# A change to a kernel

A Trainium2 kernel in raw Bass. Each change is traced through the code before it is run; then its result is given, and at the end why.

## The inputs

From the reference program:

~~~python
kernel_name = 'mk_flamingo_gated_d1_seqx_r4_45ef9e'
~~~

The reference program's inputs, by name, type and shape:

~~~text
x: float32 [4, 512, 512]
ctx_1024: float32 [4, 512, 256]
g_xattn: float32 [1]
g_ffn: float32 [1]
L0_xattn_in_proj_w: float32 [512, 256]
L0_xattn_conv_w: float32 [512, 1, 4]
L0_xattn_conv_b: float32 [512]
L0_xattn_x_proj_w: float32 [48, 512]
L0_xattn_dt_proj_w: float32 [512, 16]
L0_xattn_dt_proj_b: float32 [512]
L0_xattn_A_log: float32 [512, 16]
L0_xattn_D: float32 [512]
L0_ffn_w1: float32 [2048, 512]
L0_ffn_w2: float32 [2048, 512]
L0_ffn_w3: float32 [512, 2048]
~~~

## The kernel

This version passes the check below. Parts that the changes do not touch are left out, as marked.

~~~python
from contextlib import ExitStack
import concourse.bass as bass
from concourse import mybir
from concourse.alu_op_type import AluOpType as ALU
ACT = mybir.ActivationFunctionType
AX = mybir.AxisListType
F32 = mybir.dt.float32
BF16 = mybir.dt.bfloat16
F8 = mybir.dt.float8e4
F16 = mybir.dt.float16
P = 128
NB, L, DM = 4, 512, 512
DC = 256
NS, RANK = 16, 16
NE = DM // P
KC = DC // P
FF = 2048
KF = FF // P
NCH = FF // 512
TAPS = 4
WCOLS = DM * FF // P
GN = 2
STEPS = NS // GN
PER = NE * STEPS
ALL = NB * PER
NH = 6
LEAD = 4
MAGIC = 12582912.0
MAGIC16 = 1536.0
FRONT = {1: -1, 2: 8, 3: 17}
TOTAL = 19
PAIR = {2: 25, 3: 37, 4: 49, 5: 64, 6: 87, 7: 99}
ROWS = RANK + 2 * NS
WC = 2048
NW = 3 * WCOLS // WC
SPLIT = (2, 3)
HALF = L // 2
END = 13
SLOTS = ALL - LEAD + 1
TILE = (38, 44, 50, 56, 70, 76, 82, 88, 94, 100, 106, 112, 118, 124, 130, 136)
def tile_slot(i):
    return TILE[i]
BY_VECTOR = (14, 16, 25, 45, 49, 53, 62, 67, 68, 73, 77)
def c_by_vector(k):
    return k in BY_VECTOR
def split(k):
    return k // PER in SPLIT
# ... lines 48 to 56 left out
    def now(self):
        return self.sem, self.n
    def of(self, mark):
        return self.sem, self.at[mark] if self.known else self.at.get(mark, self.step)
def build(nc, book, x, ctx_t, in_w, xp_w, dt_w, weights, consts, out):
    u_dram = nc.dram_tensor("u_scratch", [NB, P, NE, L], F32).ap()
    xd_dram = nc.dram_tensor("xd_scratch", [NB, ROWS, L], F32).ap()
    with ExitStack() as ctx:
        def sb(name, shape, dt=F32):
            return ctx.enter_context(nc.sbuf_tensor(name, shape, dt))
        def sem(name):
            return ctx.enter_context(nc.semaphore(name))
        def line(name):
            return Line(sem("s_" + name), book, name)
        def loads(name):
            return Line(sem("d_" + name), book, name, 16)
# ... lines 73 to 85 left out
        dbank = [ctx.enter_context(nc.psum_tensor(f"da{i}", [P, GN, L], F32)) for i in range(2)]
        bank_y, bank_a, bank_b, bank_t = [ctx.enter_context(nc.psum_tensor(f"bank_{n}", [P, 512], F32))
# ... lines 88 to 157 left out
        PV, PA, PG = line("prep_vector"), line("prep_scalar"), line("prep_pool")
        FV, FA, FP = line("front_vector"), line("front_scalar"), line("front_tensor")
        GV, GA, GP = line("softplus_vector"), line("softplus_scalar"), line("dt_proj_tensor")
        HA = line("state_scalar")
        CV = line("vector_products")
        BV, BP = line("first_products"), line("first_rows_of_b")
        ZV, ZA, ZG, ZP = line("z_vector"), line("z_scalar"), line("z_pool"), line("z_tensor")
        WV, WA, WP = line("weight_vector"), line("weight_scalar"), line("weight_tensor")
        YV, YA = line("y_vector"), line("y_scalar")
        MV, MA, MP, MG = line("mlp_vector"), line("mlp_scalar"), line("mlp_tensor"), line("mlp_pool")
# ... lines 168 to 170 left out
        def where(k):
            return k // PER, k // STEPS % NE, k % STEPS
# ... lines 173 to 175 left out
        def quarters(of):
            return of.rearrange("p (n t) -> p n t", n=4)
        def flat(of):
            return of.rearrange("p a b -> p (a b)")
# ... lines 180 to 263 left out
        def dt_scalar(act, g):
            act.wait_ge(*GP.of(("dt", g)))
            ins = act.activation(dt2[g % 4], dt_bank(g)[:, :], ACT.Softplus)
            if g:
                GA.did(ins)
                ins = act.activation(dt_bank(g)[:, :], dt_bank(g)[:, :], ACT.Softplus)
            GA.did(ins, ("dt", g))
        def du_vector(v, g):
            v.wait_ge(*GA.of(("dt", g)))
            if g >= NE:
                v.wait_ge(*d_u[g // 2 % 2].of(g // 2))
                v.wait_ge(s_m1, m1_done(STEPS * (g - 3) - 1))
            GV.did(v.tensor_tensor(du2[g % 4], dt_bank(g)[:, :] if g else dt2[0], u2[g % 4], ALU.mult), ("du", g))
# ... lines 277 to 331 left out
            if 0 <= e < NE and (k - FRONT[b]) % 2 == 0:
                v.wait_ge(*FA.of(("th", b, e)))
                if e % 2 == 0 and b > 1:
                    v.wait_ge(*d_uw[e // 2].of(b - 1))
                FV.did(v.scalar_tensor_tensor(out=u_s[:, e, :], in0=conv_bank(e)[:, :], scalar=1.0, in1=vbuf[e % 2],
                                              op0=ALU.add, op1=ALU.mult), ("u", b, e))
        def front_tensor(pe, b, k):
            e, odd = (k - FRONT[b]) // 2, (k - FRONT[b]) % 2
            if 0 <= e < NE and not odd:
                if e == 0:
                    pe.wait_ge(*d_ctx[b % 2].of(b))
                if b == 1 and e == 1:
                    pe.wait_ge(*GV.of(("du", 2)))
                    pe.wait_ge(*BV.of(2))
                elif e >= 2:
                    pe.wait_ge(*FV.of(("u", b, e - 2)))
                elif b > 1:
                    pe.wait_ge(*FV.of(("u", b - 1, e + 2)))
                in_proj(pe, b, e, in_bank(b, e))
            if 0 <= e < NE and odd:
                conv_tensor(pe, b, e)
            if 0 <= e - 1 < NE and odd:
                x_proj(pe, b, e - 1)
        def row_statistics(v, i):
            b, t = i // NE, i % NE
            if t == 0:
                if b == 0:
                    v.wait_ge(*d_x.of(0))
                else:
                    v.wait_ge(*d_stage[(1, 2, 0)[b - 1]].of(("x", b)))
            rows = (xin[:, t, :], *(stage[n][:, t * L:(t + 1) * L] for n in (1, 2, 0)))[b]
            ZV.did(v.bn_stats(xbn[:, i % 4, :], rows), ("rows", i))
            if i:
                v.wait_ge(*ZV.of(("rows", i - 1)))
                ZV.did(v.bn_aggr(xmv[:, i - 1, :], xbn[:, (i - 1) % 4, :]))
            if i == 15:
                v.wait_ge(*ZV.of(("rows", i)))
                ZV.did(v.bn_aggr(xmv[:, i, :], xbn[:, i % 4, :]), "rows")
        def variance_scalar(act):
            act.wait_ge(*ZV.of("rows"))
            act.wait_ge(*PV.of("consts"))
            ZA.did(act.activation(rstd_h, xmv[:, :, 1], ACT.Identity, bias=eps), "var")
        def z_scales(act, b):
            n = slice(NE * b, NE * (b + 1))
            if b == 0:
                act.wait_ge(*ZG.of("rstd"))
                act.activation(rstd_h, rstd, ACT.Copy, scale=0.5)
            for i in range(NE * b, NE * (b + 1)):
                ins = act.activation(zmr[:, i:i + 1], xmv[:, i, 0:1], ACT.Copy, scale=rstd[:, i:i + 1])
            ZA.did(ins)
            act.wait_ge(*ZA.now())
            act.activation(zbias[:, n], zmr[:, n], ACT.Copy, scale=-1.0)
            ZA.did(act.activation(zbias_h[:, n], zmr[:, n], ACT.Copy, scale=-0.5), ("scales", b))
        def z_slot(i):
            return (26, 28, 30, 31, 36, 43, 48, 55, 69, 75, 81, 86, 98, 105, 111, 117)[i]
        def z_turn_slot(i):
            return (27, 29, 31, 32, 38, 44, 50, 56, 70, 76, 82, 88, 100, 106, 112, 119)[i]
        def z_turned_by(i):
            return i - NE if i < NE * (NB - 1) else i - NE + 1
        def z_turned_in(i):
            return i + NE if i < 2 * NE else i + NE - 1 if 2 * NE < i < 3 * NE + 1 else None
        def z_parts(i):
            b, q = i // NE, i % NE
            if b not in SPLIT:
                return [(slice(0, L), i, xin[:, q, :])]
            h, p = q // 2, q % 2
            return [(slice(HALF * j, HALF * (j + 1)), NE * b + 2 * p + j,
                     xin[:, 2 * p + j, HALF * h:HALF * (h + 1)]) for j in range(2)]
        def z_at(i):
            return xr if i < NE else gbuf[:, i % NE, :]
        def z_scalar(act, i):
            b, q = i // NE, i % NE
            if i == 0:
                act.wait_ge(*GV.of(("du", NE + 1)))
            elif b == 0:
                act.wait_ge(*ZP.of(("zt", i - 1)))
            else:
                if q == 0:
                    act.wait_ge(*d_x.of(b))
                act.wait_ge(*MA.of(("xr", i - NE)))
                if i == NE:
                    act.wait_ge(*GV.of(("du", NE)))
                else:
                    act.wait_ge(*MV.of(("g", z_turned_by(i) - 1, NCH - 1)))
            act.wait_ge(*ZA.of(("scales", b)))
            for part, n, rows in z_parts(i):
                act.activation(z_at(i)[:, part], rows, ACT.Identity, bias=zbias[:, n:n + 1], scale=rstd[:, n:n + 1])
                ins = act.activation((bank_a if b else bank_b)[:, part], rows, ACT.Tanh,
                                     bias=zbias_h[:, n:n + 1], scale=rstd_h[:, n:n + 1])
            ZA.did(ins, ("z", i))
        def z_vector(v, i):
            v.wait_ge(*ZA.of(("z", i)))
            ZV.did(v.scalar_tensor_tensor(out=z_at(i), in0=(bank_a if i >= NE else bank_b)[:, :], scalar=1.0,
                                          in1=z_at(i), op0=ALU.add, op1=ALU.mult), ("zz", i))
        def z_turn_tensor(pe, i):
            b, q = i // NE, i % NE
            pe.wait_ge(*ZV.of(("zz", i)))
            if i == 0:
                pe.wait_ge(*FA.of(("xd", NB - 1)))
            elif b == 0:
                pe.wait_ge(*YV.of(("p", i - 1)))
            else:
                pe.wait_ge(*MA.of(("xqT", z_turned_by(i))))
            for c in range(NE):
                mm = pe.transpose(bank_t[:, c * P:(c + 1) * P], z_at(i)[:, c * P:(c + 1) * P], ident[:, :])
            ZP.did(mm, ("zt", i))
        def z_turn_scalar(act, i):
            act.wait_ge(*ZP.of(("zt", i)))
            if i == NE:
                act.wait_ge(*WV.of("gx"))
            ZA.did(act.activation(gbuf[:, i % NE, :], bank_t[:, :], ACT.Identity, scale=gx_h), ("gT", i))
        def columns(of, q):
            return of[:, :, q * P:(q + 1) * P]
# ... lines 445 to 456 left out
        def gate(v, g):
            b, q = g // NE, g % NE
            v.wait_ge(s_sum, STEPS * (g + 1))
            v.wait_ge(*ZA.of(("gT", g)))
            YV.did(v.tensor_tensor(bank_y[:, :], bank_y[:, :], gbuf[:, q, :], ALU.mult))
            if b in SPLIT:
                h, p = q // 2, q % 2
                if p == 0:
                    for t in (2 * h, 2 * h + 1):
                        v.wait_ge(*d_out[t].of(NE * (b - 2) + t))
                v.wait_ge(*YV.now())
                to, rows = [of[:, 2 * h:2 * h + 2, 2 * p * P:2 * (p + 1) * P].rearrange("p c (j d) -> p j c d", j=2)
                            for of in (x2[b % 2], xin)]
                YV.did(v.tensor_tensor(to, bank_y[:, :].rearrange("p (j c d) -> p j c d", j=2, c=2), rows, ALU.add),
                       ("y", g))
                return
            if g == NE:
                v.wait_ge(*WA.of(("sign", NW - 1)))
            v.wait_ge(*YV.now())
            YV.did(v.tensor_tensor(columns(x2[b % 2], q), by_rows(bank_y[:, :]), columns(xin, q), ALU.add), ("y", g))
# ... lines 477 to 547 left out
        def m1_done(k):
            return k - 1
        def times_b(g_, k):
            b, q, s = where(k)
            g = k // STEPS
            if k >= NH:
                g_.wait_ge(s_sum, k - NH + 1)
            if s == 0 or k == 2:
                g_.wait_ge(*GV.of(("du", g)))
            if split(k):
                b, h, q, n = where_split(k)
                t = slice(HALF * h, HALF * (h + 1))
                if h == 0 and q == 0:
                    g_.wait_ge(*d_bb[n // GN].of(b))
                    g_.wait_ge(*d_bb[n // GN + 1].of(b))
                ins = g_.tensor_tensor(quarters(flat(hh[k % NH])),
                                       du2[g % 4][:, HALF * (q % 2):HALF * (q % 2 + 1)].unsqueeze(1).to_broadcast(
                                           [P, 4, HALF]), bb[:, n:n + 4, t], ALU.mult)
            else:
                if q == (1 if b == 0 and s < 2 else 0):
                    g_.wait_ge(*d_bb[s].of(b))
                ins = g_.tensor_tensor(hh[k % NH][:, :, :], du2[g % 4].unsqueeze(1).to_broadcast([P, GN, L]),
                                       bb[:, s * GN:(s + 1) * GN, :], ALU.mult)
            ins.then_inc(s_m1, 1)
        def exp(act, k, parts=(0, 1)):
            b, q, s = where(k)
            g = k // STEPS
            if 0 in parts:
                if k < 2:
                    act.wait_ge(*PV.of("zeros"))
                elif c_by_vector(k - 2):
                    act.wait_ge(*CV.of(k - 2))
                    if split(k - 2) and where_split(k - 2)[1] == 0:
                        act.wait_ge(*HA.of(k - 2))
                else:
                    act.wait_ge(s_scan, k - 1)
                if k == 0:
                    act.wait_ge(*PV.of("a_neg"))
                if s == 0 and g < NE:
                    act.wait_ge(*GA.of(("dt", g)))
            if split(k):
                b, h, q, n = where_split(k)
                da = quarters(flat(dbank[k % 2]))
                if 0 in parts and (k % PER < 2 or h == 0 and c_by_vector(k - 2)):
                    act.activation(da[:, :, 0], zero4[:, :], ACT.Copy)
                first = 1 - h
                for j in [2 * part + i for part in parts for i in range(2)]:
                    ins = act.activation(da[:, j, first:HALF],
                                         dt2[g % 4][:, HALF * (q % 2) + first:HALF * (q % 2 + 1)], ACT.Exp,
                                         scale=a_neg[:, q, n + j:n + j + 1])
            else:
                if 0 in parts and c_by_vector(k - 2):
                    act.activation(dbank[k % 2][:, :, 0], heads[:, :], ACT.Copy)
                for j in parts:
                    ins = act.activation(dbank[k % 2][:, j, 1:L], dt2[g % 4][:, 1:L], ACT.Exp,
                                         scale=a_neg[:, q, s * GN + j:s * GN + j + 1])
            if 1 in parts:
                ins.then_inc(s_exp, 1)
# ... lines 606 to 653 left out
        def times_c(g_, k):
            b, q, s = where(k)
            g_.wait_ge(s_scan, k + 1)
            if split(k):
                b, h, q, n = where_split(k)
                t = slice(HALF * h, HALF * (h + 1))
                if h == 0:
                    g_.wait_ge(*HA.of(k))
                    if q == 0:
                        g_.wait_ge(*d_cc[n // GN].of(b))
                        g_.wait_ge(*d_cc[n // GN + 1].of(b))
                ins = g_.tensor_tensor(quarters(flat(hh[k % NH])), quarters(flat(hh[k % NH])), cc[:, n:n + 4, t],
                                       ALU.mult)
            else:
                if q == 0:
                    g_.wait_ge(*d_cc[s].of(b))
                ins = g_.tensor_tensor(hh[k % NH][:, :, :], hh[k % NH][:, :, :], cc[:, s * GN:(s + 1) * GN, :],
                                       ALU.mult)
            ins.then_inc(s_m2, 1)
# ... lines 673 to 712 left out
        LAST = NB * NE - 1
# ... lines 714 to 755 left out
        def cfac_pool(g_, i, n):
            t = i % NE
            g_.wait_ge(*MA.of(("v1", i)))
            MG.did(g_.tensor_tensor(cfac[:, t:t + n], v1[:, t:t + n], nhalf[:, 0:n], ALU.pow), ("cfac", i))
# ... lines 760 to 898 left out
        def peak_vector(v, i, half):
            v.wait_ge(*MV.of(("h", i, 2 * half + 1)))
            MV.did(v.tensor_reduce(amh[:, half:half + 1], h_at(i)[:, 2 * half:2 * half + 2, :].rearrange(
                "p a b -> p (a b)"), AX.X, ALU.max, apply_absolute_value=True), ("peak", i, half))
        def v2_at(i):
            return ssv[:, 2:3] if at_end(i) else ssv[:, 1:2]
        def scales_vector(v, i, part):
            t = i % NE
            if part == 0:
                v.wait_ge(*MV.of(("peak", i, NCH - 1 if at_end(i) else 1)))
                if at_end(i):
                    MV.did(v.tensor_scalar(am1, amh[:, 0:1], amh[:, 1:2], amh[:, 2:3], ALU.max, ALU.max))
                else:
                    MV.did(v.tensor_scalar(am1, amh[:, 0:1], amh[:, 1:2], None, ALU.max))
                v.wait_ge(*MV.now())
                MV.did(v.reciprocal(ram1, am1))
            if part == 1:
                v.wait_ge(*MG.of(("rh", i)))
                v.wait_ge(*MV.now())
                MV.did(v.tensor_scalar(rk_most, rh, kk[:, t:t + 1], 127e5, ALU.mult, ALU.mult))
                MV.did(v.tensor_scalar(rk_am, rh, kk[:, t:t + 1], am1, ALU.mult, ALU.mult))
                v.wait_ge(*MV.now())
                MV.did(v.tensor_scalar(csh, ram1, 127.0, rk_most, ALU.mult, ALU.min), ("csh", i))
                MV.did(v.tensor_scalar(fin[i % 2], rk_am, 1e-5, g3d, ALU.max, ALU.mult), ("fin", i))
                v.wait_ge(*MV.now())
        def hq_scalar(act, i, half):
            if half == 0:
                act.wait_ge(*MV.of(("csh", i)))
            h = h_at(i)[:, 2 * half:2 * half + 2, :].rearrange("p a b -> p (a b)")
            MA.did(act.activation(h16_at(i, half), h, ACT.Identity, bias=magic16, scale=csh), ("hq", i, half))
        def rh_pool(g_, i):
            g_.wait_ge(*MA.of(("v2", i)))
            MG.did(g_.tensor_tensor(rh, v2_at(i), nhalf[:, 0:1], ALU.pow), ("rh", i))
# ... lines 932 to 943 left out
        def ht_tensor(pe, i, r):
            if i == LAST:
                pe.wait_ge(*(MA if r < 2 else MG).of(("hq", i, r)))
                if r == 0:
                    pe.wait_ge(*turned_by(i - 1, 0).of(("hqT", i - 1, 0)))
                elif r == 1:
                    pe.wait_ge(*MA.of(("xqT", i)))
                elif r == 2:
                    pe.wait_ge(*turned_by(i - 1, 1).of(("hqT", i - 1, 1)))
                else:
                    pe.wait_ge(*MA.of(("th", i, 3)))
            else:
                pe.wait_ge(*(MG if at_end(i) or i == END - 1 and r else MA).of(("hq", i, r)))
                if i >= END:
                    pe.wait_ge(*turned_by(i - 1, r).of(("hqT", i - 1, r)))
                elif i == END - 1:
                    if r:
                        pe.wait_ge(s_scan, ALL)
                    else:
                        pe.wait_ge(*MA.of(("xqT", i + 1)))
                elif r:
                    pe.wait_ge(*MA.of(("hqT", i, 0)))
                elif i == NE - 1:
                    pe.wait_ge(*MV.of(("out", i - 1)))
                elif z_turned_in(i + 1) is not None:
                    pe.wait_ge(*ZA.of(("gT", z_turned_in(i + 1))))
                else:
                    pe.wait_ge(*MA.of(("xqT", i + 1)))
            n, rows = hq_part(i, r)
            for j in range(n):
                mm = pe.transpose(half_words(bank_h(i, r))[:, j * P:(j + 1) * P], rows[:, j * P:(j + 1) * P], ident16[:, :])
            MP.did(mm, ("hT", i, r))
# ... lines 976 to 981 left out
        def hqt_scalar(act, i, r):
            act.wait_ge(*MP.of(("hT", i, r)))
            if r == 0 and i:
                act.wait_ge(*MP.of(("o", i - 1)))
            to, rows = hqt_part(i, r)
            MA.did(act.activation(to, rows, ACT.Identity, bias=nmagic16), ("hqT", i, r))
# ... lines 988 to 1013 left out
        TILES = range(NB * NE)
        TURNS = [(0, NE, PER), (NE, NE, 2 * PER), (2 * NE, 2, 2 * PER + 16), (2 * NE + 2, 2, 3 * PER),
# ... lines 1016 to 1018 left out
        with nc.Block() as block:
# ... lines 1020 to 1126 left out
                            elif i == 4:
                                sp.wait_ge(*FP.of(("in", NB - 1, NE - 1)))
                            elif i == 6:
                                sp.wait_ge(*FP.of(("conv", NB - 1, NE - 1)))
                            elif i == 7:
                                sp.wait_ge(*FV.of(("u", NB - 1, NE - 1)))
                            else:
                                sp.wait_ge(*WA.of(("sign", before)))
                            load_stage(round_stage(i), weight_part(i), ("round", i))
                    for b in range(1, NB):
                        for s in range(STEPS):
                            if k == last_use(b - 1, s) - LEAD + 1:
                                load_bb(b, s)
                            if k == last_use(b - 1, s) + 1:
                                load_cc(b, s)
                        if k == PER * b + 1:
                            sp.wait_ge(*x_done(NE * b - 1))
                            d_x.did(sp.dma_start(xin[:, :, :], x_rows(b)), b)
                    for i in range(END - 1):
                        if k == turned(i) + 3:
                            store_out(i)
                for i in range(END - 1, NB * NE):
                    store_out(i)
                for t in range(NE):
                    sp.wait_ge(*d_out[t].of(NE * (NB - 1) + t))
            @block.gpsimd
            def _(g_):
                for e in range(NE):
                    g_.memset(xpad0[e][:, 0:3], 0.0)
                for i in range(2):
                    ins = g_.memset(xpad[i][:, 0:3], 0.0)
                PG.did(ins, "xpad")
                g_.memset(xdt[:, :], 1.0)
                PG.did(g_.memset(xd[:, :], 1.0), "ones_row")
                PG.did(g_.memset(ident[:, :], 0.0))
                g_.wait_ge(*PG.now())
                PG.did(g_.affine_select(out=ident[:, :], in_=ident[:, :], compare_op=ALU.not_equal, fill=1.0,
                                        base=0, pattern=[[-1, P]], channel_multiplier=1), "ident")
                PG.did(g_.memset(ones[:, :], 1.0), "ones")
                for k in range(2, LEAD):
                    times_b(g_, k)
                for k in range(0, 38):
                    for first, n, done in TURNS:
                        if k == done + 4:
                            cfac_pool(g_, first, n)
                    if k < ALL and not c_by_vector(k):
                        times_c(g_, k)
                    if k + LEAD < ALL:
                        times_b(g_, k + LEAD)
                    if k == 10:
                        g_.wait_ge(*ZA.of("var"))
                        g_.wait_ge(*PV.of("consts"))
                        ZG.did(g_.tensor_tensor(rstd, rstd_h, nhalf, ALU.pow), "rstd")
                for k in range(38, 80):
                    if k < ALL and not c_by_vector(k):
                        times_c(g_, k)
                    for i in range(END):
                        if k == tile_slot(i) + 7:
                            rh_pool(g_, i)
                    if k + LEAD < ALL:
                        times_b(g_, k + LEAD)
                    for first, n, done in TURNS:
                        if k == done + 4:
                            cfac_pool(g_, first, n)
                for k in range(80, SLOTS):
                    for i in range(END):
                        if k == tile_slot(i) + 7:
                            rh_pool(g_, i)
                    if k < ALL and not c_by_vector(k):
                        times_c(g_, k)
                    for first, n, done in TURNS:
                        if k == done + 4:
                            cfac_pool(g_, first, n)
                    if k + LEAD < ALL:
                        times_b(g_, k + LEAD)
                times_c(g_, 125)
                rh_pool(g_, 12)
                times_c(g_, 126)
                times_c(g_, 127)
                hq_pool(g_, 12, 1)
                cfac_pool(g_, 14, 1)
                cfac_pool(g_, 15, 1)
                rh_pool(g_, 13)
                hq_pool(g_, 13, 0)
                hq_pool(g_, 13, 1)
                rh_pool(g_, 14)
                hq_pool(g_, 14, 0)
                hq_pool(g_, 14, 1)
                rh_pool(g_, 15)
                hq_last(g_, MG, 15, 2)
                hq_last(g_, MG, 15, 3)
            @block.scalar
            def _(act):
                act.wait_ge(*d_const.of("all"))
                PA.did(act.activation(a_neg, a_neg, ACT.Exp), "a")
                PA.did(act.activation(gates, gates, ACT.Tanh), "gates")
                act.preload_act_table_set("silu_and_others")
                first_front_scalar(act)
                act.preload_act_table_set("softplus")
                x_dbl_scalar(act, 0)
                dt_scalar(act, 0)
                exp(act, 0)
                exp(act, 1)
                dt_scalar(act, 1)
                dt_scalar(act, 2)
                dt_scalar(act, 3)
                exp(act, 2)
                exp(act, 3)
                for k in range(0, 38):
                    if k + LEAD - 2 < ALL:
                        keep_state(act, k + LEAD - 2)
                    for i in range(NW):
                        if k == round_slot(i) and rounded_by_scalar(i):
                            weight_round_scalar(act, i)
                    if k + LEAD < ALL:
                        exp(act, k + LEAD)
                    if k % STEPS == 0 and 0 < k <= PER:
                        y_keep(act, k // STEPS - 1)
                    for first, n, done in TURNS:
                        if k == done + 3:
                            center_scalar(act, first, n)
                    for b in (1, 2, 3):
                        front_scalar(act, b, k)
                    if k == 9:
                        variance_scalar(act)
                    for i in range(NW):
                        if k == sign_slot(i):
                            weight_sign(act, i)
                    for b in (1, 2, 3):
                        if k == FRONT[b] + 9:
                            x_dbl_scalar(act, b)
                    for n in PAIR:
                        if k == PAIR[n]:
                            dt_scalar(act, 2 * n)
                            dt_scalar(act, 2 * n + 1)
                    for i in range(END + 1):
                        if k == tile_slot(i) - 2:
                            xr_scalar(act, i)
                    for b in range(NB):
                        if k == (13, 34, 66, 94)[b]:
                            z_scales(act, b)
                    for i in TILES:
                        if k == z_slot(i):
                            z_scalar(act, i)
                    for i in range(END + 1):
                        if k == tile_slot(i) - 1:
                            xqt_scalar(act, i)
                    for first, n, done in TURNS:
                        if k == done + 5:
                            rows_scalar(act, first, min(n, END - first))
                            if first + n > END:
                                rows_scalar(act, END, 1)
                    for i in range(0, NW, 2):
                        if k == sum_slot(i):
                            weight_sum(act, i)
                for k in range(38, 80):
                    for i in range(END):
                        c = k - tile_slot(i) - 1
                        if 0 <= c < NCH:
                            tanh_scalar(act, i, c)
                    if k + LEAD - 2 < ALL:
                        keep_state(act, k + LEAD - 2)
                    for i in range(END - 1):
                        if k == tile_slot(i) + 9:
                            hqt_scalar(act, i, 1)
                    if k + LEAD < ALL:
                        exp(act, k + LEAD)
                    for i in range(END - 1):
                        if k == tile_slot(i) + 8:
                            hqt_scalar(act, i, 0)
                    for first, n, done in TURNS:
                        if k == done + 3:
                            center_scalar(act, first, n)
                    for i in range(END + 1):
                        if k == tile_slot(i) - 2:
                            xr_scalar(act, i)
                    for n in PAIR:
                        if k == PAIR[n]:
                            dt_scalar(act, 2 * n)
                            dt_scalar(act, 2 * n + 1)
                    for i in range(END):
                        if k == tile_slot(i) + 7:
                            hq_scalar(act, i, 0)
                            hq_scalar(act, i, 1)
                    for i in range(END):
                        if k == tile_slot(i) + 2 or k == tile_slot(i) + 4:
                            square_scalar(act, i, k - tile_slot(i) - 1)
                    for b in range(NB):
                        if k == (13, 34, 66, 94)[b]:
                            z_scales(act, b)
                    for i in TILES:
                        if i >= NE and k == z_turn_slot(i):
                            z_turn_scalar(act, i)
                    for i in range(END + 1):
                        if k == tile_slot(i) - 1:
                            xqt_scalar(act, i)
                    for i in TILES:
                        if k == z_slot(i):
                            z_scalar(act, i)
                    for first, n, done in TURNS:
                        if k == done + 5:
                            rows_scalar(act, first, min(n, END - first))
                            if first + n > END:
                                rows_scalar(act, END, 1)
                for k in range(80, SLOTS):
                    for first, n, done in TURNS:
                        if k == done + 3:
                            center_scalar(act, first, n)
                    for i in range(END):
                        c = k - tile_slot(i) - 1
                        if 0 <= c < NCH:
                            tanh_scalar(act, i, c)
                    if k + LEAD < ALL:
                        exp(act, k + LEAD)
                    if k + LEAD - 2 < ALL:
                        keep_state(act, k + LEAD - 2)
                    for i in range(END + 1):
                        if k == tile_slot(i) - 2:
                            xr_scalar(act, i)
                    for n in PAIR:
                        if k == PAIR[n]:
                            dt_scalar(act, 2 * n)
                            dt_scalar(act, 2 * n + 1)
                    for i in range(END):
                        if k == tile_slot(i) + 7:
                            hq_scalar(act, i, 0)
                            hq_scalar(act, i, 1)
                    for i in range(END - 1):
                        if k == tile_slot(i) + 9:
                            hqt_scalar(act, i, 1)
                    for i in range(END - 1):
                        if k == tile_slot(i) + 8:
                            hqt_scalar(act, i, 0)
                    for first, n, done in TURNS:
                        if k == done + 5:
                            rows_scalar(act, first, min(n, END - first))
                            if first + n > END:
                                rows_scalar(act, END, 1)
                    for i in range(END):
                        if k == tile_slot(i) + 2 or k == tile_slot(i) + 4:
                            square_scalar(act, i, k - tile_slot(i) - 1)
                    for i in range(END + 1):
                        if k == tile_slot(i) - 1:
                            xqt_scalar(act, i)
                    for i in TILES:
                        if k == z_slot(i):
                            z_scalar(act, i)
                    for i in TILES:
                        if i >= NE and k == z_turn_slot(i):
                            z_turn_scalar(act, i)
                    for b in range(NB):
                        if k == (13, 34, 66, 94)[b]:
                            z_scales(act, b)
                act.preload_act_table_set("silu_and_others")
                tanh_scalar(act, 13, 0)
                hq_scalar(act, 12, 0)
                tanh_scalar(act, 13, 1)
                hqt_scalar(act, 12, 0)
                tanh_scalar(act, 13, 2)
                center_scalar(act, 14, 1)
                center_scalar(act, 15, 1)
                rows_scalar(act, 14, 1)
                xr_scalar(act, 14)
                tanh_scalar(act, 13, 3)
                xqt_scalar(act, 14)
                square_end(act, 13, 1)
                square_end(act, 13, 2)
                square_end(act, 13, 3)
                tanh_scalar(act, 14, 0)
                tanh_scalar(act, 14, 1)
                hqt_scalar(act, 13, 0)
                xr_scalar(act, 15)
                rows_scalar(act, 15, 1)
                tanh_scalar(act, 14, 2)
                xqt_scalar(act, 15)
                hqt_scalar(act, 13, 1)
                tanh_scalar(act, 14, 3)
                square_end(act, 14, 1)
                square_end(act, 14, 2)
                square_end(act, 14, 3)
                tanh_scalar(act, 15, 0)
                tanh_scalar(act, 15, 1)
                tanh_scalar(act, 15, 2)
                square_end(act, 15, 1)
                hqt_scalar(act, 14, 0)
                tanh_scalar(act, 15, 3)
                square_end(act, 15, 2)
                square_end(act, 15, 3)
# ... lines 1415 to 1419 left out
            def _(pe):
                pe.wait_ge(*PV.of("spare"))
                warm(pe, 2, bank_y)
                pe.wait_ge(*d_w[0].of("all"))
                for e in range(NE):
                    if e == 1:
                        pe.wait_ge(*d_w[1].of("all"))
                    if e >= 2:
                        pe.wait_ge(*FA.of(("ev", 0, e - 2)))
                    in_proj(pe, 0, e, (bank_a, bank_b)[e % 2])
                pe.wait_ge(*d_in.of("all"))
                for e in range(NE):
                    if e == 0:
                        front_tensor(pe, 1, FRONT[1])
                    if e == 2:
                        warm(pe, 1, bank_b)
                    x_proj(pe, 0, e)
                dt_proj(pe, 0)
                for n in range(2 * GN):
                    spread_tensor(pe, n)
                for g in range(1, NE):
                    dt_proj(pe, g)
                for k in range(0, 38):
                    for i in range(END + 1):
                        if k == tile_slot(i) - 1:
                            xt_tensor(pe, i)
                    if 0 <= k - 1 < ALL:
                        sums(pe, k - 1)
                    for n in PAIR:
                        if k == PAIR[n]:
                            dt_proj(pe, 2 * n)
                            dt_proj(pe, 2 * n + 1)
                    for b in (1, 2, 3):
                        front_tensor(pe, b, k)
                    if k == TOTAL:
                        pe.wait_ge(*PG.of("ones"))
                        weight_total(pe)
                    for i in TILES:
                        if k == z_turn_slot(i):
                            z_turn_tensor(pe, i)
                for k in range(38, 80):
                    if 0 <= k - 1 < ALL:
                        sums(pe, k - 1)
                    for i in range(END + 1):
                        if k == tile_slot(i) - 1:
                            xt_tensor(pe, i)
                    for i in range(END - 1):
                        if k == tile_slot(i) + 9:
                            ht_tensor(pe, i, 1)
                    for i in range(END - 1):
                        if k == tile_slot(i) + 10:
                            out_tensor(pe, i, (0, 1))
                    for i in TILES:
                        if k == z_turn_slot(i):
                            z_turn_tensor(pe, i)
                    for i in range(END - 1):
                        if k == tile_slot(i) + 8:
                            ht_tensor(pe, i, 0)
                    for n in PAIR:
                        if k == PAIR[n]:
                            dt_proj(pe, 2 * n)
                            dt_proj(pe, 2 * n + 1)
                    for i in range(END + 1):
                        c = k - tile_slot(i)
                        if 0 <= c < NCH:
                            a_tensor(pe, i, c)
                    for i in range(END - 1):
                        if k == tile_slot(i) + 10:
                            out_tensor(pe, i, (2, 3))
                    for i in range(END + 1):
                        c = k - tile_slot(i)
                        if 0 <= c < NCH:
                            b_tensor(pe, i, c)
                for k in range(80, SLOTS):
                    if 0 <= k - 1 < ALL:
                        sums(pe, k - 1)
                    for n in PAIR:
                        if k == PAIR[n]:
                            dt_proj(pe, 2 * n)
                            dt_proj(pe, 2 * n + 1)
                    for i in range(END - 1):
                        if k == tile_slot(i) + 9:
                            ht_tensor(pe, i, 1)
                    for i in range(END - 1):
                        if k == tile_slot(i) + 8:
                            ht_tensor(pe, i, 0)
                    for i in range(END - 1):
                        if k == tile_slot(i) + 10:
                            out_tensor(pe, i, (0, 1))
                    for i in range(END + 1):
                        if k == tile_slot(i) - 1:
                            xt_tensor(pe, i)
                    for i in TILES:
                        if k == z_turn_slot(i):
                            z_turn_tensor(pe, i)
                    for i in range(END + 1):
                        c = k - tile_slot(i)
                        if 0 <= c < NCH:
                            a_tensor(pe, i, c)
                    for i in range(END - 1):
                        if k == tile_slot(i) + 10:
                            out_tensor(pe, i, (2, 3))
                    for i in range(END + 1):
                        c = k - tile_slot(i)
                        if 0 <= c < NCH:
                            b_tensor(pe, i, c)
                sums(pe, 125)
                sums(pe, 124)
                ab_tensor(pe, 13, 1)
                sums(pe, 126)
                sums(pe, 127)
                ht_tensor(pe, 12, 0)
                ab_tensor(pe, 13, 2)
                ab_tensor(pe, 13, 3)
                ht_tensor(pe, 12, 1)
                out_tensor(pe, 12, (0, 1))
                xt_tensor(pe, 14)
                out_tensor(pe, 12, (2, 3))
                ab_tensor(pe, 14, 0)
                ab_tensor(pe, 14, 1)
                ht_tensor(pe, 13, 0)
                ab_tensor(pe, 14, 2)
                xt_tensor(pe, 15)
                ht_tensor(pe, 13, 1)
                ab_tensor(pe, 14, 3)
                ab_tensor(pe, 15, 0)
                ab_tensor(pe, 15, 1)
                out_tensor(pe, 13)
                ab_tensor(pe, 15, 2)
                ht_tensor(pe, 14, 0)
                ab_tensor(pe, 15, 3)
                ht_tensor(pe, 14, 1)
                out_tensor(pe, 14)
                ht_tensor(pe, 15, 2)
                ht_tensor(pe, 15, 0)
                ht_tensor(pe, 15, 1)
                ht_tensor(pe, 15, 3)
                out_tensor(pe, 15, (0, 2, 1, 3))
            @block.vector
            def _(v):
                PV.did(v.memset(spare[:, :], 0.5), "spare")
# ... lines 1561 to 1585 left out
                        PV.did(v.tensor_scalar(diag_w[:, e, j, :], ident[:, :], cw[:, e, j:j + 1], None, ALU.mult),
                               "diag_w")
                first_front_vector(v)
                for n in range(2 * GN):
                    at = RANK + n
                    PV.did(v.tensor_copy(pick[:, n, :], ident[:, at:at + 1].to_broadcast([P, P])), "pick")
                for e in (2, 3):
                    for j in range(TAPS):
                        PV.did(v.tensor_scalar(diag_w[:, e, j, :], ident[:, :], cw[:, e, j:j + 1], None, ALU.mult),
                               "diag_w")
                du_vector(v, 0)
                for k in range(2):
                    first_products(v, GN * k)
                    first_products(v, GN * k + 1)
                    scan(v, k)
                for g in range(1, NE):
                    du_vector(v, g)
                scan(v, 2)
                for k in range(0, 38):
                    if k + LEAD - 1 < ALL:
                        scan(v, k + LEAD - 1)
                    if k + LEAD - 1 < ALL and c_by_vector(k + LEAD - 1):
                        times_c_vector(v, k + LEAD - 1)
                    for i in range(16):
                        if k == 1 + i // 3:
                            row_statistics(v, i)
                    for b in (1, 2, 3):
                        front_vector(v, b, k)
                    for first, n, done in TURNS:
                        if k == done + 2:
                            for i in range(first, first + n):
                                stats_vector(v, i)
                            for i in range(first, first + n):
                                aggr_vector(v, i)
                    for i in range(NW):
                        if k == round_slot(i) and not rounded_by_scalar(i):
                            weight_round(v, i, k + LEAD)
                    for i in range(NE):
                        if k == z_turn_slot(i):
                            y_first(v, i)
                    for i in TILES:
                        if k == z_slot(i):
                            z_vector(v, i)
                    for first, n, done in TURNS:
                        if k == done + 3:
                            rows_vector(v, first, n)
                    if k == TOTAL:
                        weight_mean(v)
                    for i in range(1, NW, 2):
                        if k == sum_slot(i):
                            weight_sum_vector(v, i)
                    for n in PAIR:
                        if k == PAIR[n]:
                            du_vector(v, 2 * n)
                            du_vector(v, 2 * n + 1)
                for k in range(38, 80):
                    for i in range(END):
                        if k == tile_slot(i) + 7:
                            scales_vector(v, i, 1)
                    for i in range(END):
                        c = k - tile_slot(i) - 1
                        if 0 <= c < NCH:
                            gated_vector(v, i, c)
                    if k % STEPS == 0 and PER < k <= ALL:
                        gate(v, k // STEPS - 1)
                    if k + LEAD - 1 < ALL:
                        scan(v, k + LEAD - 1)
                    if k + LEAD - 1 < ALL and c_by_vector(k + LEAD - 1):
                        times_c_vector(v, k + LEAD - 1)
                    for first, n, done in TURNS:
                        if k == done + 3:
                            rows_vector(v, first, n)
                    for i in range(END):
                        if k == tile_slot(i) + 5:
                            scales_vector(v, i, 0)
                    for first, n, done in TURNS:
                        if k == done + 2:
                            for i in range(first, first + n):
                                stats_vector(v, i)
                            for i in range(first, first + n):
                                aggr_vector(v, i)
                    for i in range(END):
                        if k == tile_slot(i) + 4:
                            peak_vector(v, i, 1)
                    for i in range(END - 1):
                        if k == tile_slot(i) + 10:
                            out_vector(v, i)
                    for i in TILES:
                        if k == z_slot(i):
                            z_vector(v, i)
                    for n in PAIR:
                        if k == PAIR[n]:
                            du_vector(v, 2 * n)
                            du_vector(v, 2 * n + 1)
                    for i in range(END):
                        if k == tile_slot(i) + 2:
                            peak_vector(v, i, 0)
                for k in range(80, SLOTS):
                    for i in range(END):
                        if k == tile_slot(i) + 7:
                            scales_vector(v, i, 1)
                    if k % STEPS == 0 and PER < k <= ALL:
                        gate(v, k // STEPS - 1)
                    for first, n, done in TURNS:
                        if k == done + 2:
                            for i in range(first, first + n):
                                stats_vector(v, i)
                            for i in range(first, first + n):
                                aggr_vector(v, i)
                    for i in range(END):
                        c = k - tile_slot(i) - 1
                        if 0 <= c < NCH:
                            gated_vector(v, i, c)
                    if k + LEAD - 1 < ALL:
                        scan(v, k + LEAD - 1)
                    for i in range(END):
                        if k == tile_slot(i) + 5:
                            scales_vector(v, i, 0)
                    for first, n, done in TURNS:
                        if k == done + 3:
                            rows_vector(v, first, n)
                    for i in range(END):
                        if k == tile_slot(i) + 4:
                            peak_vector(v, i, 1)
                    for i in range(END):
                        if k == tile_slot(i) + 2:
                            peak_vector(v, i, 0)
                    for i in range(END - 1):
                        if k == tile_slot(i) + 10:
                            out_vector(v, i)
                    for i in TILES:
                        if k == z_slot(i):
                            z_vector(v, i)
                    for n in PAIR:
                        if k == PAIR[n]:
                            du_vector(v, 2 * n)
                            du_vector(v, 2 * n + 1)
                    if k + LEAD - 1 < ALL and c_by_vector(k + LEAD - 1):
                        times_c_vector(v, k + LEAD - 1)
                scales_vector(v, 12, 1)
                gated_vector(v, 13, 0)
                gated_vector(v, 13, 1)
                gate(v, 15)
                stats_vector(v, 14)
                aggr_vector(v, 14)
                gated_vector(v, 13, 2)
                stats_vector(v, 15)
                aggr_vector(v, 15)
                rows_vector(v, 14, 1)
                hqt_vector(v, 12, 1)
                peak_end(v, 13, 1)
                gated_vector(v, 13, 3)
                peak_end(v, 13, 2)
                peak_end(v, 13, 3)
                scales_vector(v, 13, 0)
                scales_vector(v, 13, 1)
# ... lines 1742 to 1767 left out
def kernel(**inputs):
# ... lines 1769 to 1771 left out
    def blocks(a, n):
        return np.ascontiguousarray(a.reshape(n, P, -1).transpose(1, 0, 2).reshape(P, -1))
# ... lines 1774 to 1792 left out
    for known in (False, True):
        book["known"] = known
        nc = bacc.Bacc("TRN2", target_bir_lowering=False, num_devices=1)
        args = [nc.dram_tensor(n, list(a.shape), F32, kind="ExternalInput").ap() for n, a in arrays.items()]
        out = nc.dram_tensor("out", [NB, L, DM], F32, kind="ExternalOutput").ap()
# ... lines 1798 to 1801 left out
~~~

## The check

Each version is built for the chip and then run in the instruction-level simulator with its race detector on. The run must end, and the outputs must be finite and agree with the reference within bounds. A version can fail by a data race, a semaphore race, a deadlock, NaN or inf, wrong values, a read of memory that it has not written, or a refusal by the build. The simulator fills memory that was never written with NaN and refuses most reads of bytes that still belong to an earlier tile.

## Change 1, to the kernel above

~~~diff
--- before.py
+++ after.py
@@ -385,7 +385,7 @@
         def z_slot(i):
             return (26, 28, 30, 31, 36, 43, 48, 55, 69, 75, 81, 86, 98, 105, 111, 117)[i]
         def z_turn_slot(i):
-            return (27, 29, 31, 32, 38, 44, 50, 56, 70, 76, 82, 88, 100, 106, 112, 119)[i]
+            return (27, 29, 31, 32, 38, 44, 50, 56, 70, 76, 82, 88, 100, 106, 112, 118)[i]
         def z_turned_by(i):
             return i - NE if i < NE * (NB - 1) else i - NE + 1
         def z_turned_in(i):
@@ -1180,8 +1180,8 @@
                 for k in range(38, 80):
                     if k < ALL and not c_by_vector(k):
                         times_c(g_, k)
-                    for i in range(END):
-                        if k == tile_slot(i) + 7:
+                    for i in range(END - 1):
+                        if k == tile_slot(i) + 5:
                             rh_pool(g_, i)
                     if k + LEAD < ALL:
                         times_b(g_, k + LEAD)
@@ -1189,8 +1189,8 @@
                         if k == done + 4:
                             cfac_pool(g_, first, n)
                 for k in range(80, SLOTS):
-                    for i in range(END):
-                        if k == tile_slot(i) + 7:
+                    for i in range(END - 1):
+                        if k == tile_slot(i) + 5:
                             rh_pool(g_, i)
                     if k < ALL and not c_by_vector(k):
                         times_c(g_, k)
@@ -1292,7 +1292,7 @@
                     if k + LEAD < ALL:
                         exp(act, k + LEAD)
                     for i in range(END - 1):
-                        if k == tile_slot(i) + 8:
+                        if k == tile_slot(i) + 7:
                             hqt_scalar(act, i, 0)
                     for first, n, done in TURNS:
                         if k == done + 3:
@@ -1304,8 +1304,8 @@
                         if k == PAIR[n]:
                             dt_scalar(act, 2 * n)
                             dt_scalar(act, 2 * n + 1)
-                    for i in range(END):
-                        if k == tile_slot(i) + 7:
+                    for i in range(END - 1):
+                        if k == tile_slot(i) + 6:
                             hq_scalar(act, i, 0)
                             hq_scalar(act, i, 1)
                     for i in range(END):
@@ -1347,15 +1347,15 @@
                         if k == PAIR[n]:
                             dt_scalar(act, 2 * n)
                             dt_scalar(act, 2 * n + 1)
-                    for i in range(END):
-                        if k == tile_slot(i) + 7:
+                    for i in range(END - 1):
+                        if k == tile_slot(i) + 6:
                             hq_scalar(act, i, 0)
                             hq_scalar(act, i, 1)
                     for i in range(END - 1):
                         if k == tile_slot(i) + 9:
                             hqt_scalar(act, i, 1)
                     for i in range(END - 1):
-                        if k == tile_slot(i) + 8:
+                        if k == tile_slot(i) + 7:
                             hqt_scalar(act, i, 0)
                     for first, n, done in TURNS:
                         if k == done + 5:
@@ -1473,7 +1473,7 @@
                         if k == z_turn_slot(i):
                             z_turn_tensor(pe, i)
                     for i in range(END - 1):
-                        if k == tile_slot(i) + 8:
+                        if k == tile_slot(i) + 7:
                             ht_tensor(pe, i, 0)
                     for n in PAIR:
                         if k == PAIR[n]:
@@ -1501,7 +1501,7 @@
                         if k == tile_slot(i) + 9:
                             ht_tensor(pe, i, 1)
                     for i in range(END - 1):
-                        if k == tile_slot(i) + 8:
+                        if k == tile_slot(i) + 7:
                             ht_tensor(pe, i, 0)
                     for i in range(END - 1):
                         if k == tile_slot(i) + 10:
@@ -1639,8 +1639,8 @@
                             du_vector(v, 2 * n)
                             du_vector(v, 2 * n + 1)
                 for k in range(38, 80):
-                    for i in range(END):
-                        if k == tile_slot(i) + 7:
+                    for i in range(END - 1):
+                        if k == tile_slot(i) + 6:
                             scales_vector(v, i, 1)
                     for i in range(END):
                         c = k - tile_slot(i) - 1
@@ -1681,8 +1681,8 @@
                         if k == tile_slot(i) + 2:
                             peak_vector(v, i, 0)
                 for k in range(80, SLOTS):
-                    for i in range(END):
-                        if k == tile_slot(i) + 7:
+                    for i in range(END - 1):
+                        if k == tile_slot(i) + 6:
                             scales_vector(v, i, 1)
                     if k % STEPS == 0 and PER < k <= ALL:
                         gate(v, k // STEPS - 1)
~~~

### Trace

1. Hunks in diff order.
 - `z_turn_slot`: entry 15 goes from 119 to 118. It places z_turn_tensor(15) (bank_t) and z_turn_scalar(15) (gbuf[:, 3]).
 - Pool, both loops: `rh_pool` goes from slot +7 to +5 and the range from END to END - 1. It touches rh, v2_at and MG.
 - Scalar 38..79: hqt(i,0) goes from +8 to +7. hq(i,0) and hq(i,1) go from +7 to +6, range END - 1. Touches the h16 halves, csh and MA.
 - Scalar 80..124: the same two moves.
 - Tensor, both loops: ht_tensor(i,0) goes from +8 to +7 (bank_h(i,0), MP).
 - Vector, both loops: scales_vector(i,1) goes from +7 to +6, range END - 1 (rh, rk_most, rk_am, csh, fin, MV).

2. Does the range cut lose tile 12? END = 13, so END - 1 keeps tiles 0..11. SLOTS = 128 - 4 + 1 = 125, so the last k is 124. Tile 12 has slot 118; the old +7 gave 125, never reached. The new +5 or +6 would give 123 or 124 and double the tail calls, and the cut prevents that. The tail still has rh_pool(12), scales_vector(12,1) and hq_scalar(12,0). scales_vector(12,0) remains at 123. Each call occurs once.

3. Loop boundary 79/80. Tile 4 (70): rh 75, scales and hq 76, ht and hqt 77, ht(4,1) 79. Tile 5 (76): rh 81, scales and hq 82, ht and hqt 83. Both loops carry the same offsets, so nothing is dropped or repeated.

4. Does `rh_pool` at +5 get its input? It waits on `MA.of(("v2", i))`. square_scalar is called at +2 and +4; the last is c = 3, at slot +4. mean_square is partly unseen, but its final call precedes +5. Tile 11: the squares end at scalar slot 116, rh at pool 117. In the 80 loop rh is the first pool item of its slot. Scalar 116 runs exp(120), which needs scan results issued no later than vector 115 or 116. The scans need times_b issued by earlier pool slots, since times_b(k + 4) leads by four. The gated products of c = 3 are at vector slot 116. None needs pool 117, so no cycle.

5. Is rh, or csh, overwritten too soon? Chain: scales part 1 of i-1 reads rh and publishes csh(i-1); hq(i-1) waits on csh(i-1); v2(i) is a later scalar increment; rh_pool(i) waits on v2(i). For csh, part 1 of i waits on rh(i), behind v2(i), behind hq(i-1). ScalarE is strict FIFO by the Trainium skill's PSUM page, and these are completion semaphores. Inside part 1 the `v.wait_ge(*MV.now())` lines cover the vector's own read-after-write. Both close.

6. fin[i % 2] is now written at slot(i) + 6. The previous user is tile i-2, whose out_vector is at slot(i-2) + 10, at latest slot(i) - 2 for gaps of six. It precedes on the vector queue. kk: turn (4,4,64) updates at 69, tile 4 reads at 76. Turn (8,2,80) updates at 85, when tile 5 has read at 82. rows_vector is partly unseen; the visible order only becomes looser.

7. Vector at +6 waits for pool +5, and scalar hq at +6 waits for vector +6. Tile 0: rh at pool 43, after times_c(43) (needs scan 43, issued at vector 40). Scales at vector 44 is the first item of the slot. Scalar 44 then passes hq(0), and after it comes z_turn_scalar(5). That turn needs PE 44 and zz(5) of vector 43. Vector 43 does not wait on scalar 44. Middle, tile 6: pool 87, vector 88, scalar 88. Last, tile 11: pool 117, vector 118, scalar 118. No backward edge appears.

8. The sharpest question is whether `ht_tensor(i, 0)` at +7 waits for something the scalar queue places after `hqt_scalar(i, 0)`, now also at +7. That would be a deadlock. The branches:
 - i = 0, 1, 2: gT(5), gT(6), gT(7), at scalar 44, 50, 56. hqt at 45, 51, 57.
 - i = 3: MV out(2), vector 60. ht at 63.
 - i = 4, 5, 6: gT(9), gT(10), gT(11), at 76, 82, 88. hqt at 77, 83, 89.
 - i = 7: z_turned_in(8) is None (8 < 8 fails twice), so MA xqT(8), scalar 93. ht at 95.
 - i = 8, 9, 10: gT(12), gT(13), gT(14), at 100, 106, 112. hqt at 101, 107, 113.
 - i = 11: z_turned_in(12) = 15, gT(15). hqt(11,0) is at 119. In the 80 loop hqt(0) comes before z_turn_scalar in one slot, so gT(15) at 119 would have hung. The new table puts it at 118, one slot ahead. The cycle is absent.

9. Does 118 suit z_turn 15? z_scalar(15) is at 117 and waits on MV g(11, 3), vector 116. z_vector(15) is at vector 117. z_turn_tensor(15) waits on zz(15) and on xqT(z_turned_by(15)) = xqT(12), scalar 117; xt_tensor(12) is PE 117. At PE 118 the turn precedes a_tensor(12, 0). At scalar 118, hq(11) waits on vector 118's first item, then z_turn_scalar(15) waits on zt(15). All inputs come from 117 or from items already passed. gbuf[:, 3] holds what z_scalar(15) wrote and z_vector(15) rewrote in place, read by z_turn_tensor(15), whose zt(15) z_turn_scalar(15) waits on; gate(15) waits on gT(15).

10. Can bank contents be lost by moving ht(i,0)? bank_h is partly left out. The waits suggest the turning bank's sequence xqT(i+1) at +5, gT at +6, ht(i,0) at +7, ht(i,1) at +9, out at +10. Between +7 and +9 no xt or z_turn falls: tile 0 has 45 and 47 against turns 44, 50; tile 11 has 119 and 121 against 118 and xt(13) at 123. ht(i,1) waits on hqT(i,0). dt_proj at 49, 64, 87, 99 does not fall inside any interval newly opened (45-46, 51-52, 63-64, 83-84, 89-90, 95-96, 101-102) except tile 3's slot 64. There ht(3,0) at 63 now precedes dt_proj(10) and dt_proj(11) where both used to meet at 64. On PE at 64 the old order was already ht(3,0) before dt_proj, so this pair keeps its order.

11. hq(i) writes h16 at slot(i) + 6. hqt(i,0) waits on MP o(i-1), whose tensor slot is slot(i-1) + 10 = slot(i) + 4. tanh(i+1,0) at +7 precedes hqt in both scalar loops, so a_tensor(i+1,1), following ht on PE, is not starved. An alias of h16_at would sit in unseen lines; nothing printed shows one.

12. Marks are looked up through `of`, which in the second build pass reads recorded positions, so moved increments do not leave stale thresholds. `did` is unseen.

13. Weighing: no fault is met in the printed lines. The riskiest new access is ht_tensor(11,0) at 119 into its bank, closed by `pe.wait_ge(*ZA.of(("gT", z_turned_in(i + 1))))`, with gT(15) issued at 118. The forecast is a clean run; the remaining doubt is buffer aliasing in omitted helpers.

Verdict before the run: it passes the check (chance of passing: 88 in 100).

### Result

The version passed the check. It also gave the right result on a Trainium2 chip.

## Why change 1 passed

A near version deadlocked:

~~~text
DeadlockException: Deadlock detected!
simulate(): machine quiescent with 33 timeline(s) still parked — deadlock:
  core 0 I-2370: parked on SemWait { wait: SyncWait { sync_type: semaphore, id: 171, ant_name: Some("s_mlp_tensor"), wait_mode: sem_ge_imm, wait_value: Some(145), wait_reg: None }, receive_overhead_ns: 4 }
  core 0 I-324: parked on SemWait { wait: SyncWait { sync_type: semaphore, id: 169, ant_name: Some("s_mlp_vector"), wait_mode: sem_ge_imm, wait_value: Some(280), wait_reg: None }, receive_overhead_ns: 0 }
[cut]
~~~

From that version to this one:

~~~diff
--- before.py
+++ after.py
@@ -386,5 +386,5 @@
             return (26, 28, 30, 31, 36, 43, 48, 55, 69, 75, 81, 86, 98, 105, 111, 117)[i]
         def z_turn_slot(i):
-            return (27, 29, 31, 32, 38, 44, 50, 56, 70, 76, 82, 88, 100, 106, 112, 119)[i]
+            return (27, 29, 31, 32, 38, 44, 50, 56, 70, 76, 82, 88, 100, 106, 112, 118)[i]
         def z_turned_by(i):
             return i - NE if i < NE * (NB - 1) else i - NE + 1
~~~

The riskiest place is tile 11. `tile_slot(11)` is 112, so the change puts `ht_tensor(pe, 11, 0)` and `hqt_scalar(act, 11, 0)` at 119. Because `z_turned_in(12)` is 15, that transpose waits on `ZA.of(("gT", z_turned_in(i + 1)))`, the mark set by `z_turn_scalar(act, 15)`. Its place is the last entry of `z_turn_slot`, now 118, so both halves of turn 15 stand a slot ahead on their queues.

The near version differs only in that entry, 119. There the TensorE queue has `ht_tensor(11, 0)` before `z_turn_tensor(15)`. The ScalarE queue has `hqt_scalar(11, 0)`, which waits on `MP.of(("hT", i, r))`, before `z_turn_scalar(15)`. The transpose needs gT 15, and gT 15 sits behind the evacuation of that same transpose. The park on `s_mlp_tensor` at 145 is likely `hqt_scalar(11, 0)`. The park on `s_mlp_vector` at 280 is likely a follower; the message names neither call.

In the kernel before the change, tile 11's pair stood at 120, so 119 was early enough. The deciding rule is in the code: a wait blocks everything later on its queue, so its producer must not stand behind a waiter it feeds. The PSUM page of the Trainium skill gives ScalarE as strict FIFO and TensorE matmuls as running in program order.

The trace in hindsight. The forecast was right. Step 8 decided it: it listed the gate of each tile and found that gT 15 at 119 would have hung behind `hqt_scalar`. Step 9 checked that the turn's inputs are ready for 118. Step 8 named only the ScalarE order; TensorE has the same order at 119.

Step 10 is false in one place: "any interval newly opened (45-46, 51-52, 63-64, 83-84, 89-90, 95-96, 101-102)" lists seven, but tiles 0 to 11 open twelve. Missing are 57-58, 77-78, 107-108, 113-114 and 119-120. None of these holds a `dt_proj` slot, so its conclusion stands.

Steps 4, 6, 10, 11 and 12 leaned partly on left-out helpers. The pass settles the aliasing doubt for this version.

To carry over. When a wait and its evacuation move earlier by a slot on in-order queues, find for each tile the slot of the mark it waits on, and where the slots are equal compare the order inside the loop body on both queues. Check the last tile separately when its producer's slot comes from an irregular table.
